# A change to a kernel

A Trainium2 kernel in raw Bass. Each change is traced through the code before it is run; then its result is given, and at the end why.

## The inputs

From the reference program:

~~~python
kernel_name = 'mk_audio_tower_d1_tok_aud1d512_r4_2ed2b3'
~~~

The reference program's inputs, by name, type and shape:

~~~text
x: float32 [64, 5000]
L0_tok_weight: float32 [16, 5000, 128]
L0_tok_bias: float32 [16, 128]
L0_tok_mask: float32 [5000, 128]
L0_attn_W_dq: float32 [128, 64]
L0_attn_W_uq: float32 [64, 128]
L0_attn_W_qr: float32 [64, 16]
L0_attn_W_dkv: float32 [128, 85]
L0_attn_W_ukv: float32 [85, 256]
L0_attn_W_kr: float32 [128, 16]
L0_attn_W_o: float32 [128, 128]
L0_attn_q_ln_g: float32 [64]
L0_attn_q_ln_b: float32 [64]
L0_attn_kv_ln_g: float32 [85]
L0_attn_kv_ln_b: float32 [85]
L0_ffn_gate_w: float32 [64, 128]
L0_ffn_w1: float32 [64, 128, 64]
L0_ffn_w3: float32 [64, 128, 64]
L0_ffn_w2: float32 [64, 64, 128]
L0_ffn_sw1: float32 [128, 128]
L0_ffn_sw3: float32 [128, 128]
L0_ffn_sw2: float32 [128, 128]
~~~

## The kernel

This version passes the check below. Parts that the changes do not touch are left out, as marked.

~~~python
import math
from contextlib import ExitStack
import numpy as np
import concourse.bass as bass
from concourse import mybir
ALU = mybir.AluOpType
ACT = mybir.ActivationFunctionType
AX = mybir.AxisListType
F32 = mybir.dt.float32
BF16 = mybir.dt.bfloat16
U32 = mybir.dt.uint32
I32 = mybir.dt.int32
P = 128
B, S, G, D = 64, 16, 5000, 128
NCH = 2 * B * (S // 2) // P
GC = G // P
GREM = G - GC * P
UC = GC // 3
UNITS = 6
RING = 2 * UNITS
NH, DH, R = 8, 16, 2
DK = DH + R
QP, KVP, RD = D // 2, 2 * D // 3, D // 8
E, H = 64, 64
SLOTS = 64
PAIRS = E // 2
PG = 4
GROUPS = PAIRS // PG
ROUTE_SCALE = 2.5
CAP = 256
POOL_UNIT = 2
EPS = 1e-5
NEG = -3.0e38
SCALE = 1.0 / math.sqrt(DK)
FAR = 100000.0
C_ID, C_IOTA, C_COS, C_SIN, C_W = 0, 128, 192, 208, 224
M_BEFORE, M_UPTO, M_SAME, M_W = 0, P, 2 * P, 3 * P
def shape_constants():
    c = np.zeros((P, C_W), np.float32)
    c[:, C_ID:C_ID + P] = np.eye(P)
    c[:, C_IOTA:C_IOTA + E] = np.arange(E)
    c[:, C_COS:C_COS + S] = np.cos(np.arange(S))
    c[:, C_SIN:C_SIN + S] = np.sin(np.arange(S))
    return c
def order_masks():
    half, batch = np.arange(P) // B, np.arange(P) % B
    m = np.zeros((P, M_W), np.float32)
    m[:, M_BEFORE:M_BEFORE + P] = batch[:, None] < batch[None, :]
    m[:, M_UPTO:M_UPTO + P] = batch[:, None] <= batch[None, :]
    m[:, M_SAME:M_SAME + P] = batch[:, None] * 2 + half[:, None] < batch[None, :] * 2 + half[None, :]
    return m
def tower_kernel(nc, x, tok_w, tok_b, tok_mask, W_dq, W_uq, W_qr, W_dkv, W_ukv, W_kr, W_o,
                 q_ln_g, q_ln_b, kv_ln_g, kv_ln_b, gate_w, w1, w3, w2, sw1, sw3, sw2, consts, masks, out):
    with ExitStack() as ctx:
        def sb(name, shape, dt=F32):
            return ctx.enter_context(nc.sbuf_tensor(name, shape, dt))
        def sem(name):
            return ctx.enter_context(nc.semaphore(name))
        xs_dram = nc.dram_tensor("expert_inputs", (E * SLOTS, D), F32, kind="Internal").ap()
        ys_dram = nc.dram_tensor("expert_outputs", (E * SLOTS, D), F32, kind="Internal").ap()
        bank = [ctx.enter_context(nc.psum_tensor(f"bank{i}", [P, 512], F32)) for i in range(8)]
# ... lines 62 to 68 left out
        ltri = sb("ltri", [P, P], BF16)
        ones = sb("ones", [P, P], BF16)
# ... lines 71 to 74 left out
        woT = sb("woT", [P, D])
        gwT = sb("gwT", [P, E])
# ... lines 77 to 79 left out
        half = sb("half", [P, 2])
        hres = sb("hres", [P, NCH, D])
        xf = sb("xf", [P, NCH, D])
        xfT = sb("xfT", [P, NCH * P])
        xnT = sb("xnT", [P, P])
        stats = sb("stats", [P, 4, 6])
        mv = sb("mv", [P, 4, 2])
        rstd = sb("rstd", [P, 4])
        qkn = sb("qkn", [P, QP + KVP])
# ... lines 89 to 97 left out
        top = sb("top", [P, NCH, 8])
        topi = sb("topi", [P, NCH, 8], U32)
        ew = sb("ew", [P, 3, NCH, 2])
        wts = sb("wts", [P, NCH, 2])
        msel = sb("msel", [P, E], BF16)
        flag = sb("flag", [P, 2])
        flag_i = sb("flag_i", [P, 1], I32)
        msum = sb("msum", [P, NCH, E], BF16)
        rank = sb("rank", [P, 2])
        slot = sb("slot", [P, NCH, 2])
        far = sb("far", [P, 2])
        s_idx = sb("scatter_index", [P, NCH, 2], U32)
        g_idx = sb("gather_index", [P, NCH, 2], U32)
        wrem = w2p[0:GREM + 1, 0:S, :]
        def ring_view(a, n):
            return ring[:, a:a + n]
# ... lines 114 to 124 left out
        sw2s = ring_view(17152, D)
        xst = w13[0:B].rearrange("p e a h -> p (e a h)")[:, 0:G]
        wo, gw, mrem = hres[:, NCH - 1, :], hres[:, NCH - 2, :], hres[:, NCH - 3, :]
        xn, oT = qkn[:, 0:D], xnT
        rjunk = prod[:, 0:2 * E].rearrange("p (k e) -> p k e", k=2)
        m_in = ring_view(0, M_W)
        m_bf = ring_view(512, M_W // 2).bitcast(BF16)
# ... lines 132 to 137 left out
        ident = cst[:, C_ID:C_ID + P]
        iota = cst[:, C_IOTA:C_IOTA + E]
# ... lines 140 to 147 left out
        s_xTp, s_xTs, s_wTp, s_wT, s_rope = (sem("x_transposed"), sem("xT_copied"), sem("w_transposed"),
                                             sem("wT_copied"), sem("rope_turned"))
        s_masked, s_pmask, s_remm, s_tok = sem("piece_masked"), sem("unit_masked_pool"), sem("rem_masked"), sem("third_summed")
        s_hres, s_var, s_rstd = sem("h_kept"), sem("variance"), sem("rstd")
        s_xn, s_xnT, s_xnTs, s_proj = sem("xn"), sem("xn_transposed"), sem("xnT_copied"), sem("projected")
        s_qkn, s_qkT, s_qkTs, s_qkv, s_kv = (sem("qk_normed"), sem("qk_transposed"), sem("qkT_copied"), sem("qkv"),
                                             sem("qkv_copied"))
        s_sc, s_p, s_o, s_oT, s_oTs, s_att = (sem("scores"), sem("probs"), sem("heads"), sem("o_transposed"),
                                              sem("oT_copied"), sem("attended"))
        s_xf, s_xfT, s_xfTs, s_gate = sem("xf"), sem("xf_transposed"), sem("xfT_copied"), sem("gate_logits")
        s_sel, s_count, s_rank, s_slot, s_scat = (sem("selected"), sem("counted_before"), sem("ranked"), sem("slots"),
                                                  sem("scattered"))
        s_top, s_exp, s_gidx = sem("top2"), sem("top2_exp"), sem("gather_slots")
# ... lines 161 to 177 left out
        def pool_masks(j, q):
            return q == POOL_UNIT and j < NCH - 1
        def pieces(j):
            return [(q, a, b) for q in range(UNITS) if not pool_masks(j, q) for a, b in ((0, 7), (7, UC))]
        def pieces_until(j, q):
            return sum(len(pieces(i)) for i in range(j)) + sum(u <= q for u, _, _ in pieces(j))
        def unit(j, q, a=0, b=UC):
            r = (j % 2) * UNITS + q
            return ring[:, (r * UC + a) * D:(r * UC + b) * D]
        block = ctx.enter_context(nc.Block())
        @block.sync
        def _(sp):
            for j in range(NCH):
                for q in range(UNITS):
                    t, par = q // 2, q % 2
                    if j == 0 and par == 0:
                        sp.dma_start(mask[:, t * UC * D:(t + 1) * UC * D],
                                     tm[:, t * UC * D:(t + 1) * UC * D]).then_inc(s_mask[t], 16)
                    if j >= 2:
                        sp.wait_ge(s_tok, 3 * (j - 2) + t + 1)
                    sp.dma_start(unit(j, q), tw[2 * j + par, :, t * UC * D:(t + 1) * UC * D]).then_inc(
                        s_ring[(j % 2) * UNITS + q], 16)
                    if j == 0 and q == 0:
                        sp.dma_start(xst, x).then_inc(s_x, 16)
                    if j == 0 and q == UNITS - 1:
                        sp.dma_start(wrem[0:GREM], tok_w[:, GC * P:G, :].rearrange("e g n -> g e n")).then_inc(s_rem, 16)
                        sp.dma_start(wrem[GREM:GREM + 1], tok_b.rearrange("(a e) n -> a e n", a=1)).then_inc(s_rem, 16)
                        sp.dma_start(mrem[0:GREM, :], tok_mask[GC * P:G, :]).then_inc(s_mrem, 16)
            sp.wait_ge(s_xTp, 5)
            sp.dma_start(w13[:, :, 0, :], w1.rearrange("e d h -> d e h")).then_inc(s_w13, 16)
            sp.dma_start(w13[:, :, 1, :], w3.rearrange("e d h -> d e h")).then_inc(s_w13, 16)
            sp.wait_ge(s_tok, 3 * NCH)
            sp.dma_start(sw13[:, 0, :], sw1).then_inc(s_sw, 16)
            sp.dma_start(sw13[:, 1, :], sw3).then_inc(s_sw, 16)
            sp.dma_start(sw2s, sw2).then_inc(s_sw, 16)
            for par in range(2):
                sp.dma_start(w2p[64 * par:64 * par + 64], w2[par::2].rearrange("i h d -> h i d")).then_inc(s_w2, 16)
            sp.wait_ge(s_scat, 16 * 2 * NCH)
            for i in range(4):
                sp.dma_start(xs[:, 8 * i:8 * i + 8, :],
                             xs_dram[1024 * i:1024 * (i + 1), :].rearrange("(i p) d -> p i d", p=P)).then_inc(s_xs[i], 16)
            for g in range(GROUPS):
                sp.wait_ge(s_ys, g + 1)
                sp.dma_start(ys_dram[512 * g:512 * (g + 1), :].rearrange("(i p) d -> p i d", p=P),
                             ys[:, PG * g:PG * g + PG, :]).then_inc(s_yout, 16)
            def write_out():
                for i in range(NCH // 2):
                    sp.wait_ge(s_fin, 2 * i + 2)
                    for par in range(2):
                        sp.dma_start(out[:, 4 * i + par:4 * i + 4:2, :],
                                     fin[64 * par:64 * par + 64, 2 * i:2 * i + 2, :]).then_inc(s_out, 16)
            write_out()
            sp.wait_ge(s_out, 16 * NCH)
            full = sp.value_load(flag_i[0:1, 0:1], min_val=0, max_val=1)
            with sp.If(full == 1):
                sp.wait_ge(s_yout, 16 * GROUPS)
                sp.dma_start(m_in, masks).then_inc(s_fm, 16)
                sp.wait_ge(s_facc, 1 + NCH * PAIRS)
                for par in range(2):
                    sp.dma_start(out[:, par::2, :], fin[64 * par:64 * par + 64]).then_inc(s_out, 16)
                sp.wait_ge(s_out, 16 * (NCH + 2))
        @block.gpsimd
        def _(pool):
            pool.memset(prod[:, 0:2048], 0.0).then_inc(s_zsrc, 1)
            pool.memset(half[:], -0.5).then_inc(s_pool, 1)
            pool.wait_ge(s_ones, 1)
            pool.affine_select(out=ltri[:], in_=ones[:], pattern=[[1, P]], compare_op=ALU.is_ge, fill=0.0,
                               base=-1, channel_multiplier=-1).then_inc(s_ltri, 1)
            pool.wait_ge(s_pool, 1)
            def root(n, w):
                pool.wait_ge(s_var, n)
                pool.tensor_tensor(rstd[:, 0:w], mv[:, 0:w, 1], half[:, 0:w], ALU.pow).then_inc(s_rstd, 1)
            def mask_unit(j):
                if j < NCH - 1:
                    q = POOL_UNIT
                    pool.wait_ge(s_ring[(j % 2) * UNITS + q], 16 * (j // 2 + 1))
                    if j == 0:
                        pool.wait_ge(s_mask[q // 2], 16)
                    pool.tensor_tensor(unit(j, q), unit(j, q), mask[:, (q // 2) * UC * D:(q // 2 + 1) * UC * D],
                                       ALU.mult).then_inc(s_pmask, 1)
            mask_unit(0)
            for j in range(NCH):
                root(3 * j + 1, 1)
                root(3 * j + 2, 2)
                mask_unit(j + 1)
                root(3 * j + 3, 1)
                if j == 0:
                    pool.wait_ge(s_zero, 32)
                pool.wait_ge(s_slot, j + 1)
                for k in range(2):
                    pool.indirect_dma_start(
                        out=xs_dram, out_offset=bass.IndirectOffsetOnAxis(ap=s_idx[:, j, k:k + 1], axis=0),
                        in_=xf[:, j, :], in_offset=None, bounds_check=E * SLOTS - 1, oob_is_err=False).then_inc(s_scat, 16)
            pool.wait_ge(s_gidx, 1)
            pool.wait_ge(s_yout, 16 * GROUPS)
            for j in range(NCH):
                for k in range(2):
                    pool.indirect_dma_start(
                        out=yg[:, 2 * j + k, :], out_offset=None, in_=ys_dram,
                        in_offset=bass.IndirectOffsetOnAxis(ap=g_idx[:, j, k:k + 1], axis=0),
                        bounds_check=E * SLOTS - 1, oob_is_err=False).then_inc(s_yg[j], 16)
        @block.scalar
        def _(act):
# ... lines 281 to 301 left out
            act.wait_ge(s_wTp, 1)
            act.copy(woT[:], bank[7][:, 0:D]).then_inc(s_wT, 1)
            act.copy(gwT[:], bank[7][:, D:D + E]).then_inc(s_wT, 1)
            def keep_h(j):
                act.wait_ge(s_tok, 3 * j + 3)
                act.copy(hres[:, j, :], bank[j % 2][:, 0:D]).then_inc(s_hres, 1)
                act.wait_ge(s_xnT, j + 1)
                act.copy(xnT[:], bank[2][:, 0:P]).then_inc(s_xnTs, 1)
            def copy_qkv(j):
                act.wait_ge(s_qkT, j + 1)
                act.activation(cqT[0:QP, :], bank[2][0:QP, 0:P], ACT.Identity, bias=lnp[0:QP, 1:2], scale=lnp[0:QP, 0:1])
                act.activation(ckvT[0:KVP, :], bank[2][0:KVP, P:2 * P], ACT.Identity,
                               bias=lnp[0:KVP, 3:4], scale=lnp[0:KVP, 2:3]).then_inc(s_qkTs, 1)
                act.copy(kcat[:, 2 * j:2 * j + 2, :, DH:DK].rearrange("p a h r -> p a r h"),
                         bank[5][:, 0:2 * RD].rearrange("p (a r h) -> p a r h", a=2, r=R))
                act.wait_ge(s_qkv, j + 1)
                act.copy(qcat[:, :, 0:DH], bank[3][:, 0:D].rearrange("p (h d) -> p h d", d=DH))
                act.copy(qcat[:, :, DH:DK].rearrange("p h r -> p r h"), bank[3][:, D:D + RD].rearrange("p (r h) -> p r h", r=R))
                act.copy(kcat[:, 2 * j:2 * j + 2, :, 0:DH],
                         bank[4][:].rearrange("p (a f) -> p a f", a=2)[:, :, 0:D].rearrange("p a (h d) -> p a h d", d=DH)
                         ).then_inc(s_kv, 1)
                act.copy(vcat[:, 2 * j:2 * j + 2, :],
                         bank[4][:].rearrange("p (a f) -> p a f", a=2)[:, :, D:2 * D]).then_inc(s_kv, 1)
            def probs(j):
                n = 2 * j + 2
                act.wait_ge(s_sc, j + 1)
                act.activation(sc[:, 0, 0:n * NH], sc[:, 1, 0:n * NH], ACT.Exp, scale=SCALE).then_inc(s_p, 1)
            def copy_oT(j):
                act.wait_ge(s_oT, j + 1)
                act.copy(oT[:], bank[2][:, 256:384]).then_inc(s_oTs, 1)
            def copy_xfT(j):
                act.wait_ge(s_xfT, j + 1)
                act.copy(xfT[:, P * j:P * j + P], bank[2][:, 384:512]).then_inc(s_xfTs, 1)
            act.wait_ge(s_qw, 16 * 6)
            for j in range(NCH):
                keep_h(j)
                copy_qkv(j)
                probs(j)
                copy_oT(j)
                copy_xfT(j)
            act.wait_ge(s_top, NCH)
            act.activation(ew[:, 0], top[:, :, 0:2], ACT.Exp, scale=-1.0).then_inc(s_exp, 1)
            for i in range(2):
                act.wait_ge(s_sh1, i + 1)
                act.activation(ssil[i], bank[2 + 2 * i][:], ACT.Silu).then_inc(s_ssil, 1)
            def silu(g):
                act.wait_ge(s_m1, g + 1)
                if g >= 2:
                    act.wait_ge(s_hm, g - 1)
                act.activation(sil[g % 2], bank[2 + g % 2][:].rearrange("p (i f) -> p i f", f=2 * H)[:, :, 0:H],
                               ACT.Silu).then_inc(s_sil, 1)
            def copy_midT(g):
                act.wait_ge(s_t2, g + 1)
                if g >= 2:
                    act.wait_ge(s_m2, g - 1)
                act.copy(hT[g % 2], bank[4 + g % 2][:]).then_inc(s_hT, 1)
            def copy_y(g):
                act.wait_ge(s_m2, g + 1)
                act.copy(ys[:, PG * g:PG * g + PG, :], bank[6 + g % 2][:].rearrange("p (i d) -> p i d", d=D)).then_inc(s_ys, 1)
# ... lines 361 to 378 left out
        def _(pe):
# ... lines 380 to 390 left out
            def sum_genes(j, t, a, b):
                for par in range(2):
                    q = 2 * t + par
                    if pool_masks(j, q):
                        pe.wait_ge(s_pmask, j + 1)
                    else:
                        pe.wait_ge(s_masked, pieces_until(j, q))
                if t == 0 and a == 0 and j >= 2:
                    pe.wait_ge(s_hres, j - 1)
                for c in range(a, b):
                    for par in range(2):
                        last = pe.matmul(bank[j % 2][64 * par:64 * par + 64, 0:D], xT[:, (UC * t + c) * B:(UC * t + c + 1) * B],
                                         unit(j, 2 * t + par, c, c + 1), start=(t == 0 and c == 0), stop=False)
                if t == 2:
                    if j == 0:
                        pe.wait_ge(s_remm, 1)
                        pe.wait_ge(s_rem, 32)
                    for par in range(2):
                        last = pe.matmul(bank[j % 2][64 * par:64 * par + 64, 0:D], xrem[0:GREM + 1, :],
                                         wrem[:, 2 * j + par, :], start=False, stop=True)
                if b == UC:
                    last.then_inc(s_tok, 1)
            def project(j):
                pe.wait_ge(s_xn, j + 1)
                if j >= 1:
                    pe.wait_ge(s_xfTs, j)
                pe.transpose(bank[2][:, 0:P], xn, ident).then_inc(s_xnT, 1)
                pe.wait_ge(s_xnTs, j + 1)
                if j >= 1:
                    pe.wait_ge(s_xf, j)
                    pe.wait_ge(s_kv, 2 * j)
                pe.matmul(bank[3][:, 0:QP + KVP], xnT[:], wproj[:], start=True, stop=True).then_inc(s_proj, 1)
                for par in range(2):
                    for hf in range(2):
                        pe.matmul(bank[5][64 * hf:64 * hf + 64, RD * par:RD * par + RD], xnT[:, 64 * par:64 * par + 64],
                                  wkr[:, 2 * j + par].rearrange("p r h -> p (r h)"), start=True, stop=True)
            def qkv(j):
                pe.wait_ge(s_qkn, j + 1)
                pe.transpose(bank[2][0:QP, 0:P], qkn[:, 0:QP], ident)
                pe.transpose(bank[2][0:KVP, P:2 * P], qkn[:, QP:], ident).then_inc(s_qkT, 1)
                pe.wait_ge(s_qkTs, j + 1)
                for hf in range(2):
                    pe.matmul(bank[3][64 * hf:64 * hf + 64, D:D + RD], cqT[0:QP, 64 * hf:64 * hf + 64],
                              wqr[0:QP, 2 * j + hf].rearrange("p r h -> p (r h)"), start=True, stop=True)
                pe.matmul(bank[3][:, 0:D], cqT[0:QP, :], wuq[0:QP, :], start=True, stop=True)
                for par in range(2):
                    for hf in range(2):
                        last = pe.matmul(bank[4][64 * hf:64 * hf + 64, 256 * par:256 * par + 256],
                                         ckvT[0:KVP, 64 * par:64 * par + 64], wukv[0:KVP, :], start=True, stop=True)
                last.then_inc(s_qkv, 1)
            def attend(j):
                pe.wait_ge(s_o, j + 1)
                pe.transpose(bank[2][:, 256:384], o[:, 1, :], ident).then_inc(s_oT, 1)
                pe.wait_ge(s_oTs, j + 1)
                pe.matmul(bank[5][:, D:2 * D], oT[:], woT[:], start=True, stop=True).then_inc(s_att, 1)
            def gate(j):
                pe.wait_ge(s_xf, j + 1)
                pe.transpose(bank[2][:, 384:512], xf[:, j, :], ident).then_inc(s_xfT, 1)
                pe.wait_ge(s_xfTs, j + 1)
                if j >= 1:
                    pe.wait_ge(s_slot, j)
                pe.matmul(bank[6][:, 0:E], xfT[:, P * j:P * j + P], gwT[:], start=True, stop=True).then_inc(s_gate, 1)
            def rank_tokens(j):
                pe.wait_ge(s_sel, j + 1)
                last = pe.matmul(bank[7][:, 0:E], ltri[:], msel[:], start=True, stop=(j == 0))
                if j >= 1:
                    pe.wait_ge(s_count, j)
                    last = pe.matmul(bank[7][:, 0:E], ones[:], msum[:, j - 1, :], start=False, stop=True)
                last.then_inc(s_rank, 1)
            for j in range(NCH + 1):
                if j == 1:
                    pe.wait_ge(s_wT, 2)
                    pe.wait_ge(s_ltri, 1)
                    pe.wait_ge(s_rope, 2)
                    pe.wait_ge(s_qw, 16 * 6)
                    pe.wait_ge(s_pw, 16 * 4)
                if j >= 1:
                    project(j - 1)
                if j < NCH:
                    sum_genes(j, 0, 0, 7)
                if j >= 1:
                    qkv(j - 1)
                if j < NCH:
                    sum_genes(j, 0, 7, UC)
                if j >= 1:
                    attend(j - 1)
                if j < NCH:
                    sum_genes(j, 1, 0, 7)
                if j >= 1:
                    gate(j - 1)
                if j < NCH:
                    sum_genes(j, 1, 7, UC)
                if j >= 1:
                    rank_tokens(j - 1)
                if j < NCH:
                    sum_genes(j, 2, 0, UC)
            pe.wait_ge(s_sw, 48)
            for i in range(2):
                for a in range(2):
                    last = pe.matmul(bank[2 + 2 * i + a][:], sw13[:, a, :], xfT[:, 512 * i:512 * i + 512], start=True, stop=True)
                last.then_inc(s_sh1, 1)
            pe.wait_ge(s_slot, NCH)
            pe.wait_ge(s_count, NCH)
            pe.matmul(bank[0][:, 0:E], ones[:], msum[:, NCH - 1, :], start=True, stop=True).then_inc(s_total, 1)
# ... lines 495 to 500 left out
            def turn_xs(g):
                if g % 2 == 0:
                    pe.wait_ge(s_xs[g // 2], 16)
                if g == 0:
                    pe.wait_ge(s_flag, 1)
                if g >= 2:
                    pe.wait_ge(s_xsT, g - 1)
                for i in range(PG):
                    last = pe.transpose(bank[g % 2][:, i * P:(i + 1) * P], xs[:, PG * g + i, :], ident)
                last.then_inc(s_t1, 1)
# ... lines 511 to 524 left out
            def turn_mid(g):
                pe.wait_ge(s_hm, g + 1)
                if g >= 2:
                    pe.wait_ge(s_hT, g - 1)
                for i in range(PG):
                    last = pe.transpose(bank[4 + g % 2][:, i * P:(i + 1) * P], hm[g % 2][:, i, :], ident)
                last.then_inc(s_t2, 1)
            def down(g):
                pe.wait_ge(s_hT, g + 1)
                if g == 0:
                    pe.wait_ge(s_w2, 32)
                    pe.wait_ge(s_shared, 2)
                if g >= 2:
                    pe.wait_ge(s_ys, g - 1)
                for i in range(PG):
                    last = pe.matmul(bank[6 + g % 2][:, i * D:(i + 1) * D], hT[g % 2][:, i * P:(i + 1) * P],
                                     w2p[:, PG * g + i, :], start=True, stop=True)
                last.then_inc(s_m2, 1)
# ... lines 543 to 553 left out
            with pe.If(full == 1):
# ... lines 555 to 563 left out
                with pe.Fori(0, PAIRS) as i:
                    for j in range(NCH):
# ... lines 566 to 572 left out
                        pe.matmul(bank[2][:, 0:D], f_midT, w2p[:].rearrange("p i d -> p (i d)")[:, bass.ds(i * D, D)],
                                  start=True, stop=True).then_inc(s_f2, 1)
        @block.vector
        def _(dve):
            chain = [0]
            norms = [0]
            def mark(ins):
                chain[0] += 1
                ins.then_inc(s_dve, 1)
            def marked():
                dve.wait_ge(s_dve, chain[0])
            def then(ins):
                mark(ins)
                marked()
            dve.memset(ones[:], 1.0).then_inc(s_ones, 1)
            dve.memset(xrem[0:GREM + 1, :], 1.0).then_inc(s_onesx, 1)
            def turn_rope():
                dve.wait_ge(s_cst, 16)
                dve.wait_ge(s_pw, 64)
                for n, w, wr in ((P, wkr, 0), (QP, wqr, 1)):
                    win = rope_in[0:n, wr, :].rearrange("p (a h r) -> p a r h", a=1, r=R)
                    x1, x2 = (win[:, :, r, :].to_broadcast([n, S, NH]) for r in range(R))
                    cos, sin = (cst[0:n, c:c + S].rearrange("p (s a) -> p s a", a=1).to_broadcast([n, S, NH])
                                for c in (C_COS, C_SIN))
                    tmp = sc[0:n, 0, 0:S * NH].rearrange("p (s h) -> p s h", h=NH)
                    tmp2 = sc[0:n, 1, 0:S * NH].rearrange("p (s h) -> p s h", h=NH)
                    if wr:
                        dve.wait_ge(s_rope, 1)
                    mark(dve.tensor_tensor(w[0:n, :, 0, :], x1, cos, ALU.mult))
                    mark(dve.tensor_tensor(tmp, x2, sin, ALU.mult))
                    mark(dve.tensor_tensor(w[0:n, :, 1, :], x2, cos, ALU.mult))
                    mark(dve.tensor_tensor(tmp2, x1, sin, ALU.mult))
                    marked()
                    dve.tensor_tensor(w[0:n, :, 0, :], w[0:n, :, 0, :], tmp, ALU.subtract)
                    dve.tensor_tensor(w[0:n, :, 1, :], w[0:n, :, 1, :], tmp2, ALU.add).then_inc(s_rope, 1)
            def mask_piece(j, n):
                if j == NCH or n >= len(pieces(j)):
                    return
                q, a, b = pieces(j)[n]
                dve.wait_ge(s_ring[(j % 2) * UNITS + q], 16 * (j // 2 + 1))
                if j == 0 and q % 2 == 0:
                    dve.wait_ge(s_mask[q // 2], 16)
                m = (q // 2) * UC
                dve.tensor_tensor(unit(j, q, a, b), unit(j, q, a, b), mask[:, (m + a) * D:(m + b) * D],
                                  ALU.mult).then_inc(s_masked, 1)
            def aggregate(n):
                for i in range(n):
                    mark(dve.bn_aggr(mv[:, i, :], stats[:, i, :]))
                marked()
                dve.tensor_scalar(mv[:, 0:n, 1], mv[:, 0:n, 1], EPS, None, ALU.add).then_inc(s_var, 1)
                norms[0] += 1
            def norm(out, v, i):
                return dve.tensor_scalar(out, v, mv[:, i, 0:1], rstd[:, i:i + 1], ALU.subtract, ALU.mult)
            def scores(j):
                n, f = 2 * j + 2, NH * DK
                dve.wait_ge(s_kv, 2 * j + 1)
                if j == 0:
                    dve.wait_ge(s_zero, 32)
                pr = prod[:, 0:n * f].rearrange("p (s f) -> p s f", f=f)
                then(dve.tensor_tensor(pr, kcat[:, 0:n].rearrange("p s h d -> p s (h d)"),
                                       qcat[:].rearrange("p (a h) d -> p a (h d)", a=1).to_broadcast([P, n, f]), ALU.mult))
                then(dve.tensor_reduce(sc[:, 0, 0:n * NH], prod[:, 0:n * f].rearrange("p (s d) -> p s d", d=DK), AX.X, ALU.add))
                then(dve.memset(sc[0:64, 0, (n - 1) * NH:n * NH], NEG))
                sv = sc[:, 0, 0:n * NH].rearrange("p (s h) -> p s h", h=NH)
                then(dve.tensor_reduce(mx[:, 0, :], sv.rearrange("p s h -> p h s"), AX.X, ALU.max))
                dve.tensor_tensor(sc[:, 1, 0:n * NH].rearrange("p (s h) -> p s h", h=NH), sv,
                                  mx[:, 0:1, :].to_broadcast([P, n, NH]), ALU.subtract).then_inc(s_sc, 1)
            def heads(j):
                n = 2 * j + 2
                dve.wait_ge(s_p, j + 1)
                dve.wait_ge(s_kv, 2 * j + 2)
                pv = sc[:, 0, 0:n * NH].rearrange("p (s h) -> p s h", h=NH)
                mark(dve.tensor_reduce(mx[:, 1, :], pv.rearrange("p s h -> p h s"), AX.X, ALU.add))
                pr = prod[:, 0:n * D].rearrange("p (f d) -> p f d", d=DH)
                then(dve.tensor_tensor(pr, vcat[:, 0:n, :].rearrange("p s (h d) -> p (s h) d", d=DH),
                                       sc[:, 0, 0:n * NH].rearrange("p (f a) -> p f a", a=1).to_broadcast([P, n * NH, DH]), ALU.mult))
                mark(dve.reciprocal(mx[:, 2, :], mx[:, 1, :]))
                then(dve.tensor_reduce(o[:, 0, :], prod[:, 0:n * D].rearrange("p (s f) -> p f s", f=D), AX.X, ALU.add))
                dve.tensor_tensor(o[:, 1, :].rearrange("p (h d) -> p h d", d=DH), o[:, 0, :].rearrange("p (h d) -> p h d", d=DH),
                                  mx[:, 2, :].rearrange("p (h a) -> p h a", a=1).to_broadcast([P, NH, DH]), ALU.mult).then_inc(s_o, 1)
            for c in range(NCH + 1):
                j = c - 1
                mask_piece(c, 0)
                if c >= 1:
                    dve.wait_ge(s_hres, j + 1)
                    mark(dve.bn_stats(stats[:, 0, :], hres[:, j, :]))
                mask_piece(c, 1)
                if c >= 1:
                    marked()
                    aggregate(1)
                mask_piece(c, 2)
                if c >= 1:
                    dve.wait_ge(s_rstd, norms[0])
                    norm(xn, hres[:, j, :], 0).then_inc(s_xn, 1)
                mask_piece(c, 3)
                if c == 0:
                    turn_rope()
                if c >= 1:
                    dve.wait_ge(s_proj, j + 1)
                    mark(dve.bn_stats(stats[:, 0, :], bank[3][:, 0:QP]))
                    mark(dve.bn_stats(stats[:, 1, :], bank[3][:, QP:QP + KVP]))
                    marked()
                    aggregate(2)
                mask_piece(c, 4)
                if c >= 1:
                    dve.wait_ge(s_rstd, norms[0])
                    norm(qkn[:, 0:QP], bank[3][:, 0:QP], 0)
                    norm(qkn[:, QP:], bank[3][:, QP:QP + KVP], 1).then_inc(s_qkn, 1)
                mask_piece(c, 5)
                mask_piece(c, 6)
                if c >= 1:
                    scores(j)
                mask_piece(c, 7)
                if c >= 1:
                    heads(j)
                mask_piece(c, 8)
                if c >= 1:
                    dve.wait_ge(s_att, j + 1)
                    then(dve.tensor_tensor(hres[:, j, :], hres[:, j, :], bank[5][:, D:2 * D], ALU.add))
                    then(dve.bn_stats(stats[:, 0, :], hres[:, j, :]))
                    aggregate(1)
                mask_piece(c, 9)
                if c >= 1:
                    dve.wait_ge(s_rstd, norms[0])
                    norm(xf[:, j, :], hres[:, j, :], 0).then_inc(s_xf, 1)
                mask_piece(c, 10)
                if c >= 1:
                    dve.wait_ge(s_gate, j + 1)
                    then(dve.max(top[:, j, :], bank[6][:, 0:E]))
                    if j >= 1:
                        dve.wait_ge(s_rank, j)
                    dve.tensor_scalar(msel[:], bank[6][:, 0:E], top[:, j, 1:2], None, ALU.is_ge).then_inc(s_sel, 1)
                    dve.max_index(topi[:, j, :], top[:, j, :], bank[6][:, 0:E]).then_inc(s_top, 1)
                    dve.wait_ge(s_sel, j + 1)
                    if j >= 1:
                        dve.wait_ge(s_count, j)
                        dve.tensor_tensor(msum[:, j, :], msum[:, j - 1, :], msel[:], ALU.add).then_inc(s_count, 1)
                    else:
                        dve.tensor_copy(msum[:, 0, :], msel[:]).then_inc(s_count, 1)
                mask_piece(c, 11)
                if c == 0:
                    dve.wait_ge(s_rem, 32)
                    dve.wait_ge(s_mrem, 16)
                    dve.tensor_tensor(wrem[0:GREM], wrem[0:GREM],
                                      mrem[0:GREM, :].rearrange("p (a n) -> p a n", a=1).to_broadcast([GREM, S, D]),
                                      ALU.mult).then_inc(s_remm, 1)
                if c >= 1:
                    dve.wait_ge(s_rank, j + 1)
                    dve.wait_ge(s_top, j + 1)
                    for k in range(2):
                        mark(dve.scalar_tensor_tensor(rjunk[:, k], iota, topi[:, j, k:k + 1], bank[7][:, 0:E],
                                                      ALU.is_equal, ALU.mult, accum_out=rank[:, k:k + 1]))
                    marked()
                    mark(dve.scalar_tensor_tensor(slot[:, j, :], topi[:, j, 0:2], float(SLOTS), rank[:], ALU.mult, ALU.add))
                    mark(dve.tensor_scalar(far[:], rank[:], float(SLOTS), FAR, ALU.is_ge, ALU.mult))
                    marked()
                    dve.tensor_tensor(s_idx[:, j, :], slot[:, j, :], far[:], ALU.add).then_inc(s_slot, 1)
            dve.tensor_scalar(g_idx[:], slot[:], float(E * SLOTS - 1), None, ALU.min).then_inc(s_gidx, 1)
            dve.wait_ge(s_tok, 3 * NCH)
            for i in range(2):
# ... lines 733 to 751 left out
            def copy_xsT(g):
                dve.wait_ge(s_t1, g + 1)
                if g >= 2:
                    dve.wait_ge(s_m1, g - 1)
                dve.tensor_copy(xsT[g % 2], bank[g % 2][:]).then_inc(s_xsT, 1)
# ... lines 757 to 813 left out
_INS = ['x', 'L0_tok_weight', 'L0_tok_bias', 'L0_tok_mask', 'L0_attn_W_dq', 'L0_attn_W_uq', 'L0_attn_W_qr', 'L0_attn_W_dkv',
        'L0_attn_W_ukv', 'L0_attn_W_kr', 'L0_attn_W_o', 'L0_attn_q_ln_g', 'L0_attn_q_ln_b', 'L0_attn_kv_ln_g',
        'L0_attn_kv_ln_b', 'L0_ffn_gate_w', 'L0_ffn_w1', 'L0_ffn_w3', 'L0_ffn_w2', 'L0_ffn_sw1', 'L0_ffn_sw3', 'L0_ffn_sw2']
_OUTS = [((B, S, D), 'float32')]
def kernel(**inputs):
# ... lines 819 to 824 left out
    for name in _INS:
        a = _np.ascontiguousarray(inputs[name])
        arrays[f"in_{name}_dram"] = a
        args.append(nc.dram_tensor(f"in_{name}_dram", a.shape, _mybir.dt.from_np(a.dtype), kind="ExternalInput").ap())
    for name, c in (("consts_dram", shape_constants()), ("masks_dram", order_masks())):
        arrays[name] = c
        args.append(nc.dram_tensor(name, c.shape, _mybir.dt.from_np(c.dtype), kind="ExternalInput").ap())
    for i, (shape, dtype) in enumerate(_OUTS):
        dt = _mybir.dt.from_np(_np.dtype(dtype))
        args.append(nc.dram_tensor(f"out_{i}_dram", shape, dt, kind="ExternalOutput").ap())
# ... lines 835 to 839 left out
~~~

## The check

Each version is built for the chip and then run in the instruction-level simulator with its race detector on. The run must end, and the outputs must be finite and agree with the reference within bounds. A version can fail by a data race, a semaphore race, a deadlock, NaN or inf, wrong values, a read of memory that it has not written, or a refusal by the build. The simulator fills memory that was never written with NaN and refuses most reads of bytes that still belong to an earlier tile. The race detector takes semaphore waits and drains, with what follows from them, as order. Queue order serves between TensorE's matmuls and transposes, except in the row-tile case below; on another engine it does not order a compute instruction's write after an earlier compute instruction's read, whatever the distance. It also counts as data races, when nothing orders them, two engines on one PSUM bank and 32-partition quadrant, reads included; two matmuls from different row tiles of one tiling mode into one bank and quadrant; and two Pool instructions in which different Q7 cores both read or both write the same 16 partitions, the cores being counted from each operand's start partition. A wait on an engine's compute instruction covers its earlier compute instructions. Most reads of SBUF or PSUM bytes last written under another tensor's name are refused, padding included.

## Change 1, to the kernel above

~~~diff
--- before.py
+++ after.py
@@ -28,7 +28,7 @@
 GROUPS = PAIRS // PG
 ROUTE_SCALE = 2.5
 CAP = 256
-POOL_UNIT = 2
+POOL_UNIT = 4
 EPS = 1e-5
 NEG = -3.0e38
 SCALE = 1.0 / math.sqrt(DK)
@@ -82,6 +82,7 @@
         xf = sb("xf", [P, NCH, D])
         xfT = sb("xfT", [P, NCH * P])
         xnT = sb("xnT", [P, P])
+        oT = sb("oT", [P, P])
         stats = sb("stats", [P, 4, 6])
         mv = sb("mv", [P, 4, 2])
         rstd = sb("rstd", [P, 4])
@@ -125,7 +126,7 @@
         sw2s = ring_view(17152, D)
         xst = w13[0:B].rearrange("p e a h -> p (e a h)")[:, 0:G]
         wo, gw, mrem = hres[:, NCH - 1, :], hres[:, NCH - 2, :], hres[:, NCH - 3, :]
-        xn, oT = qkn[:, 0:D], xnT
+        xn = qkn[:, 0:D]
         rjunk = prod[:, 0:2 * E].rearrange("p (k e) -> p k e", k=2)
         m_in = ring_view(0, M_W)
         m_bf = ring_view(512, M_W // 2).bitcast(BF16)
@@ -148,7 +149,9 @@
         s_xTp, s_xTs, s_wTp, s_wT, s_rope = (sem("x_transposed"), sem("xT_copied"), sem("w_transposed"),
                                              sem("wT_copied"), sem("rope_turned"))
         s_masked, s_pmask, s_remm, s_tok = sem("piece_masked"), sem("unit_masked_pool"), sem("rem_masked"), sem("third_summed")
-        s_hres, s_var, s_rstd = sem("h_kept"), sem("variance"), sem("rstd")
+        s_hres = sem("h_kept")
+        s_var_h, s_var_qk, s_var_h2 = sem("variance_h"), sem("variance_qk"), sem("variance_h2")
+        s_rstd_h, s_rstd_qk, s_rstd_h2 = sem("rstd_h"), sem("rstd_qk"), sem("rstd_h2")
         s_xn, s_xnT, s_xnTs, s_proj = sem("xn"), sem("xn_transposed"), sem("xnT_copied"), sem("projected")
         s_qkn, s_qkT, s_qkTs, s_qkv, s_kv = (sem("qk_normed"), sem("qk_transposed"), sem("qkT_copied"), sem("qkv"),
                                              sem("qkv_copied"))
@@ -244,9 +247,9 @@
             pool.affine_select(out=ltri[:], in_=ones[:], pattern=[[1, P]], compare_op=ALU.is_ge, fill=0.0,
                                base=-1, channel_multiplier=-1).then_inc(s_ltri, 1)
             pool.wait_ge(s_pool, 1)
-            def root(n, w):
+            def root(s_var, n, a, b, s_rstd):
                 pool.wait_ge(s_var, n)
-                pool.tensor_tensor(rstd[:, 0:w], mv[:, 0:w, 1], half[:, 0:w], ALU.pow).then_inc(s_rstd, 1)
+                pool.tensor_tensor(rstd[:, a:b], mv[:, a:b, 1], half[:, 0:b - a], ALU.pow).then_inc(s_rstd, 1)
             def mask_unit(j):
                 if j < NCH - 1:
                     q = POOL_UNIT
@@ -255,12 +258,16 @@
                         pool.wait_ge(s_mask[q // 2], 16)
                     pool.tensor_tensor(unit(j, q), unit(j, q), mask[:, (q // 2) * UC * D:(q // 2 + 1) * UC * D],
                                        ALU.mult).then_inc(s_pmask, 1)
-            mask_unit(0)
-            for j in range(NCH):
-                root(3 * j + 1, 1)
-                root(3 * j + 2, 2)
-                mask_unit(j + 1)
-                root(3 * j + 3, 1)
+            for c in range(NCH + 2):
+                if 1 <= c <= NCH:
+                    root(s_var_h, c, 0, 1, s_rstd_h)
+                    root(s_var_qk, c, 1, 3, s_rstd_qk)
+                if c >= 2:
+                    root(s_var_h2, c - 1, 3, 4, s_rstd_h2)
+                mask_unit(c)
+                j = c - 2
+                if j < 0:
+                    continue
                 if j == 0:
                     pool.wait_ge(s_zero, 32)
                 pool.wait_ge(s_slot, j + 1)
@@ -305,6 +312,7 @@
             def keep_h(j):
                 act.wait_ge(s_tok, 3 * j + 3)
                 act.copy(hres[:, j, :], bank[j % 2][:, 0:D]).then_inc(s_hres, 1)
+            def copy_xnT(j):
                 act.wait_ge(s_xnT, j + 1)
                 act.copy(xnT[:], bank[2][:, 0:P]).then_inc(s_xnTs, 1)
             def copy_qkv(j):
@@ -328,17 +336,22 @@
                 act.activation(sc[:, 0, 0:n * NH], sc[:, 1, 0:n * NH], ACT.Exp, scale=SCALE).then_inc(s_p, 1)
             def copy_oT(j):
                 act.wait_ge(s_oT, j + 1)
-                act.copy(oT[:], bank[2][:, 256:384]).then_inc(s_oTs, 1)
+                act.copy(oT[:], bank[6][:, 0:P]).then_inc(s_oTs, 1)
             def copy_xfT(j):
                 act.wait_ge(s_xfT, j + 1)
-                act.copy(xfT[:, P * j:P * j + P], bank[2][:, 384:512]).then_inc(s_xfTs, 1)
+                act.copy(xfT[:, P * j:P * j + P], bank[6][:, 256:384]).then_inc(s_xfTs, 1)
             act.wait_ge(s_qw, 16 * 6)
-            for j in range(NCH):
-                keep_h(j)
-                copy_qkv(j)
-                probs(j)
-                copy_oT(j)
-                copy_xfT(j)
+            for c in range(1, NCH + 2):
+                if c <= NCH:
+                    keep_h(c - 1)
+                    copy_xnT(c - 1)
+                if c >= 2:
+                    probs(c - 2)
+                    copy_oT(c - 2)
+                if c <= NCH:
+                    copy_qkv(c - 1)
+                if c >= 2:
+                    copy_xfT(c - 2)
             act.wait_ge(s_top, NCH)
             act.activation(ew[:, 0], top[:, :, 0:2], ACT.Exp, scale=-1.0).then_inc(s_exp, 1)
             for i in range(2):
@@ -412,12 +425,9 @@
                     last.then_inc(s_tok, 1)
             def project(j):
                 pe.wait_ge(s_xn, j + 1)
-                if j >= 1:
-                    pe.wait_ge(s_xfTs, j)
                 pe.transpose(bank[2][:, 0:P], xn, ident).then_inc(s_xnT, 1)
                 pe.wait_ge(s_xnTs, j + 1)
                 if j >= 1:
-                    pe.wait_ge(s_xf, j)
                     pe.wait_ge(s_kv, 2 * j)
                 pe.matmul(bank[3][:, 0:QP + KVP], xnT[:], wproj[:], start=True, stop=True).then_inc(s_proj, 1)
                 for par in range(2):
@@ -440,50 +450,48 @@
                 last.then_inc(s_qkv, 1)
             def attend(j):
                 pe.wait_ge(s_o, j + 1)
-                pe.transpose(bank[2][:, 256:384], o[:, 1, :], ident).then_inc(s_oT, 1)
+                pe.transpose(bank[6][:, 0:P], o[:, 1, :], ident).then_inc(s_oT, 1)
                 pe.wait_ge(s_oTs, j + 1)
-                pe.matmul(bank[5][:, D:2 * D], oT[:], woT[:], start=True, stop=True).then_inc(s_att, 1)
+                pe.matmul(bank[6][:, P:P + D], oT[:], woT[:], start=True, stop=True).then_inc(s_att, 1)
             def gate(j):
                 pe.wait_ge(s_xf, j + 1)
-                pe.transpose(bank[2][:, 384:512], xf[:, j, :], ident).then_inc(s_xfT, 1)
+                pe.transpose(bank[6][:, 256:384], xf[:, j, :], ident).then_inc(s_xfT, 1)
                 pe.wait_ge(s_xfTs, j + 1)
                 if j >= 1:
                     pe.wait_ge(s_slot, j)
-                pe.matmul(bank[6][:, 0:E], xfT[:, P * j:P * j + P], gwT[:], start=True, stop=True).then_inc(s_gate, 1)
+                pe.matmul(bank[7][:, 0:E], xfT[:, P * j:P * j + P], gwT[:], start=True, stop=True).then_inc(s_gate, 1)
             def rank_tokens(j):
                 pe.wait_ge(s_sel, j + 1)
-                last = pe.matmul(bank[7][:, 0:E], ltri[:], msel[:], start=True, stop=(j == 0))
+                pe.wait_ge(s_top, j + 1)
+                last = pe.matmul(bank[7][:, E:2 * E], ltri[:], msel[:], start=True, stop=(j == 0))
                 if j >= 1:
                     pe.wait_ge(s_count, j)
-                    last = pe.matmul(bank[7][:, 0:E], ones[:], msum[:, j - 1, :], start=False, stop=True)
+                    last = pe.matmul(bank[7][:, E:2 * E], ones[:], msum[:, j - 1, :], start=False, stop=True)
                 last.then_inc(s_rank, 1)
-            for j in range(NCH + 1):
-                if j == 1:
+            for c in range(NCH + 2):
+                if c == 1:
                     pe.wait_ge(s_wT, 2)
                     pe.wait_ge(s_ltri, 1)
                     pe.wait_ge(s_rope, 2)
                     pe.wait_ge(s_qw, 16 * 6)
                     pe.wait_ge(s_pw, 16 * 4)
-                if j >= 1:
-                    project(j - 1)
-                if j < NCH:
-                    sum_genes(j, 0, 0, 7)
-                if j >= 1:
-                    qkv(j - 1)
-                if j < NCH:
-                    sum_genes(j, 0, 7, UC)
-                if j >= 1:
-                    attend(j - 1)
-                if j < NCH:
-                    sum_genes(j, 1, 0, 7)
-                if j >= 1:
-                    gate(j - 1)
-                if j < NCH:
-                    sum_genes(j, 1, 7, UC)
-                if j >= 1:
-                    rank_tokens(j - 1)
-                if j < NCH:
-                    sum_genes(j, 2, 0, UC)
+                if 1 <= c <= NCH:
+                    project(c - 1)
+                if c >= 2:
+                    attend(c - 2)
+                if 1 <= c <= NCH:
+                    qkv(c - 1)
+                if c < NCH:
+                    sum_genes(c, 0, 0, UC)
+                if c >= 2:
+                    gate(c - 2)
+                if c < NCH:
+                    sum_genes(c, 1, 0, 7)
+                if c >= 2:
+                    rank_tokens(c - 2)
+                if c < NCH:
+                    sum_genes(c, 1, 7, UC)
+                    sum_genes(c, 2, 0, UC)
             pe.wait_ge(s_sw, 48)
             for i in range(2):
                 for a in range(2):
@@ -575,7 +583,6 @@
         @block.vector
         def _(dve):
             chain = [0]
-            norms = [0]
             def mark(ins):
                 chain[0] += 1
                 ins.then_inc(s_dve, 1)
@@ -606,7 +613,7 @@
                     dve.tensor_tensor(w[0:n, :, 0, :], w[0:n, :, 0, :], tmp, ALU.subtract)
                     dve.tensor_tensor(w[0:n, :, 1, :], w[0:n, :, 1, :], tmp2, ALU.add).then_inc(s_rope, 1)
             def mask_piece(j, n):
-                if j == NCH or n >= len(pieces(j)):
+                if j >= NCH or n >= len(pieces(j)):
                     return
                 q, a, b = pieces(j)[n]
                 dve.wait_ge(s_ring[(j % 2) * UNITS + q], 16 * (j // 2 + 1))
@@ -615,12 +622,11 @@
                 m = (q // 2) * UC
                 dve.tensor_tensor(unit(j, q, a, b), unit(j, q, a, b), mask[:, (m + a) * D:(m + b) * D],
                                   ALU.mult).then_inc(s_masked, 1)
-            def aggregate(n):
-                for i in range(n):
+            def aggregate(a, b, s_var):
+                for i in range(a, b):
                     mark(dve.bn_aggr(mv[:, i, :], stats[:, i, :]))
                 marked()
-                dve.tensor_scalar(mv[:, 0:n, 1], mv[:, 0:n, 1], EPS, None, ALU.add).then_inc(s_var, 1)
-                norms[0] += 1
+                dve.tensor_scalar(mv[:, a:b, 1], mv[:, a:b, 1], EPS, None, ALU.add).then_inc(s_var, 1)
             def norm(out, v, i):
                 return dve.tensor_scalar(out, v, mv[:, i, 0:1], rstd[:, i:i + 1], ALU.subtract, ALU.mult)
             def scores(j):
@@ -633,6 +639,8 @@
                                        qcat[:].rearrange("p (a h) d -> p a (h d)", a=1).to_broadcast([P, n, f]), ALU.mult))
                 then(dve.tensor_reduce(sc[:, 0, 0:n * NH], prod[:, 0:n * f].rearrange("p (s d) -> p s d", d=DK), AX.X, ALU.add))
                 then(dve.memset(sc[0:64, 0, (n - 1) * NH:n * NH], NEG))
+            def less_max(j):
+                n = 2 * j + 2
                 sv = sc[:, 0, 0:n * NH].rearrange("p (s h) -> p s h", h=NH)
                 then(dve.tensor_reduce(mx[:, 0, :], sv.rearrange("p s h -> p h s"), AX.X, ALU.max))
                 dve.tensor_tensor(sc[:, 1, 0:n * NH].rearrange("p (s h) -> p s h", h=NH), sv,
@@ -650,83 +658,87 @@
                 then(dve.tensor_reduce(o[:, 0, :], prod[:, 0:n * D].rearrange("p (s f) -> p f s", f=D), AX.X, ALU.add))
                 dve.tensor_tensor(o[:, 1, :].rearrange("p (h d) -> p h d", d=DH), o[:, 0, :].rearrange("p (h d) -> p h d", d=DH),
                                   mx[:, 2, :].rearrange("p (h a) -> p h a", a=1).to_broadcast([P, NH, DH]), ALU.mult).then_inc(s_o, 1)
-            for c in range(NCH + 1):
-                j = c - 1
+            def choose(j):
+                dve.wait_ge(s_gate, j + 1)
+                then(dve.max(top[:, j, :], bank[7][:, 0:E]))
+                if j >= 1:
+                    dve.wait_ge(s_rank, j)
+                dve.tensor_scalar(msel[:], bank[7][:, 0:E], top[:, j, 1:2], None, ALU.is_ge).then_inc(s_sel, 1)
+                dve.max_index(topi[:, j, :], top[:, j, :], bank[7][:, 0:E]).then_inc(s_top, 1)
+                dve.wait_ge(s_sel, j + 1)
+                if j >= 1:
+                    dve.wait_ge(s_count, j)
+                    dve.tensor_tensor(msum[:, j, :], msum[:, j - 1, :], msel[:], ALU.add).then_inc(s_count, 1)
+                else:
+                    dve.tensor_copy(msum[:, 0, :], msel[:]).then_inc(s_count, 1)
+            def place(j):
+                dve.wait_ge(s_rank, j + 1)
+                dve.wait_ge(s_top, j + 1)
+                for k in range(2):
+                    mark(dve.scalar_tensor_tensor(rjunk[:, k], iota, topi[:, j, k:k + 1], bank[7][:, E:2 * E],
+                                                  ALU.is_equal, ALU.mult, accum_out=rank[:, k:k + 1]))
+                marked()
+                mark(dve.scalar_tensor_tensor(slot[:, j, :], topi[:, j, 0:2], float(SLOTS), rank[:], ALU.mult, ALU.add))
+                mark(dve.tensor_scalar(far[:], rank[:], float(SLOTS), FAR, ALU.is_ge, ALU.mult))
+                marked()
+                dve.tensor_tensor(s_idx[:, j, :], slot[:, j, :], far[:], ALU.add).then_inc(s_slot, 1)
+            for c in range(NCH + 2):
+                a, b = c - 1, c - 2
+                project, attend = 0 <= a < NCH, b >= 0
                 mask_piece(c, 0)
-                if c >= 1:
-                    dve.wait_ge(s_hres, j + 1)
-                    mark(dve.bn_stats(stats[:, 0, :], hres[:, j, :]))
+                if attend:
+                    scores(b)
+                if project:
+                    dve.wait_ge(s_hres, a + 1)
+                    then(dve.bn_stats(stats[:, 0, :], hres[:, a, :]))
+                    aggregate(0, 1, s_var_h)
                 mask_piece(c, 1)
-                if c >= 1:
-                    marked()
-                    aggregate(1)
+                if project:
+                    dve.wait_ge(s_rstd_h, a + 1)
+                    norm(xn, hres[:, a, :], 0).then_inc(s_xn, 1)
+                if attend:
+                    less_max(b)
                 mask_piece(c, 2)
-                if c >= 1:
-                    dve.wait_ge(s_rstd, norms[0])
-                    norm(xn, hres[:, j, :], 0).then_inc(s_xn, 1)
-                mask_piece(c, 3)
                 if c == 0:
                     turn_rope()
-                if c >= 1:
-                    dve.wait_ge(s_proj, j + 1)
-                    mark(dve.bn_stats(stats[:, 0, :], bank[3][:, 0:QP]))
-                    mark(dve.bn_stats(stats[:, 1, :], bank[3][:, QP:QP + KVP]))
+                if project:
+                    dve.wait_ge(s_proj, a + 1)
+                    mark(dve.bn_stats(stats[:, 1, :], bank[3][:, 0:QP]))
+                    mark(dve.bn_stats(stats[:, 2, :], bank[3][:, QP:QP + KVP]))
                     marked()
-                    aggregate(2)
+                    aggregate(1, 3, s_var_qk)
+                if attend:
+                    heads(b)
+                if project:
+                    dve.wait_ge(s_rstd_qk, a + 1)
+                    norm(qkn[:, 0:QP], bank[3][:, 0:QP], 1)
+                    norm(qkn[:, QP:], bank[3][:, QP:QP + KVP], 2).then_inc(s_qkn, 1)
+                mask_piece(c, 3)
                 mask_piece(c, 4)
-                if c >= 1:
-                    dve.wait_ge(s_rstd, norms[0])
-                    norm(qkn[:, 0:QP], bank[3][:, 0:QP], 0)
-                    norm(qkn[:, QP:], bank[3][:, QP:QP + KVP], 1).then_inc(s_qkn, 1)
+                if attend:
+                    dve.wait_ge(s_att, b + 1)
+                    then(dve.tensor_tensor(hres[:, b, :], hres[:, b, :], bank[6][:, P:P + D], ALU.add))
+                    then(dve.bn_stats(stats[:, 3, :], hres[:, b, :]))
+                    aggregate(3, 4, s_var_h2)
                 mask_piece(c, 5)
+                if attend:
+                    dve.wait_ge(s_rstd_h2, b + 1)
+                    norm(xf[:, b, :], hres[:, b, :], 3).then_inc(s_xf, 1)
                 mask_piece(c, 6)
-                if c >= 1:
-                    scores(j)
                 mask_piece(c, 7)
-                if c >= 1:
-                    heads(j)
+                if attend:
+                    choose(b)
                 mask_piece(c, 8)
-                if c >= 1:
-                    dve.wait_ge(s_att, j + 1)
-                    then(dve.tensor_tensor(hres[:, j, :], hres[:, j, :], bank[5][:, D:2 * D], ALU.add))
-                    then(dve.bn_stats(stats[:, 0, :], hres[:, j, :]))
-                    aggregate(1)
-                mask_piece(c, 9)
-                if c >= 1:
-                    dve.wait_ge(s_rstd, norms[0])
-                    norm(xf[:, j, :], hres[:, j, :], 0).then_inc(s_xf, 1)
-                mask_piece(c, 10)
-                if c >= 1:
-                    dve.wait_ge(s_gate, j + 1)
-                    then(dve.max(top[:, j, :], bank[6][:, 0:E]))
-                    if j >= 1:
-                        dve.wait_ge(s_rank, j)
-                    dve.tensor_scalar(msel[:], bank[6][:, 0:E], top[:, j, 1:2], None, ALU.is_ge).then_inc(s_sel, 1)
-                    dve.max_index(topi[:, j, :], top[:, j, :], bank[6][:, 0:E]).then_inc(s_top, 1)
-                    dve.wait_ge(s_sel, j + 1)
-                    if j >= 1:
-                        dve.wait_ge(s_count, j)
-                        dve.tensor_tensor(msum[:, j, :], msum[:, j - 1, :], msel[:], ALU.add).then_inc(s_count, 1)
-                    else:
-                        dve.tensor_copy(msum[:, 0, :], msel[:]).then_inc(s_count, 1)
-                mask_piece(c, 11)
+                if attend:
+                    place(b)
+                for n in range(9, 12):
+                    mask_piece(c, n)
                 if c == 0:
                     dve.wait_ge(s_rem, 32)
                     dve.wait_ge(s_mrem, 16)
                     dve.tensor_tensor(wrem[0:GREM], wrem[0:GREM],
                                       mrem[0:GREM, :].rearrange("p (a n) -> p a n", a=1).to_broadcast([GREM, S, D]),
                                       ALU.mult).then_inc(s_remm, 1)
-                if c >= 1:
-                    dve.wait_ge(s_rank, j + 1)
-                    dve.wait_ge(s_top, j + 1)
-                    for k in range(2):
-                        mark(dve.scalar_tensor_tensor(rjunk[:, k], iota, topi[:, j, k:k + 1], bank[7][:, 0:E],
-                                                      ALU.is_equal, ALU.mult, accum_out=rank[:, k:k + 1]))
-                    marked()
-                    mark(dve.scalar_tensor_tensor(slot[:, j, :], topi[:, j, 0:2], float(SLOTS), rank[:], ALU.mult, ALU.add))
-                    mark(dve.tensor_scalar(far[:], rank[:], float(SLOTS), FAR, ALU.is_ge, ALU.mult))
-                    marked()
-                    dve.tensor_tensor(s_idx[:, j, :], slot[:, j, :], far[:], ALU.add).then_inc(s_slot, 1)
             dve.tensor_scalar(g_idx[:], slot[:], float(E * SLOTS - 1), None, ALU.min).then_inc(s_gidx, 1)
             dve.wait_ge(s_tok, 3 * NCH)
             for i in range(2):
~~~

### Trace

1. The diff in order:
- `POOL_UNIT` 2→4: Pool masks unit q=4 (third 2, par 0).
- New `oT` [P,P] F32; `oT` no longer aliases `xnT`.
- `s_var`/`s_rstd` split into h, qk and h2 pairs.
- `root` takes a semaphore pair and columns a:b of `mv`/`rstd`. Pool loop runs c=0..9, with scatter for j=c-2.
- ACT: `keep_h` split, order changed; `copy_oT` and `copy_xfT` read bank 6.
- PE: two waits leave `project`; attend moves to bank 6, gate logits to bank 7 cols 0:64, ranks to bank 7 cols 64:128; `rank_tokens` gains an `s_top` wait; loop is skewed by one.
- DVE: `scores` split into `scores`/`less_max`, `choose` and `place` become functions, loop skewed, stats slots 0 / 1-2 / 3.

2. Counts. NCH=8, UC=13. For j<7, `pieces(j)` holds 10 entries over q=0,1,2,3,5; for j=7 it holds 12. Calls n=0..8 and 9..11 cover all of them, and `j >= NCH` guards c=8,9. `s_tok` increments only at b==UC, in t=0 (0,UC), t=1 (7,UC) and t=2, so 3 per j; SP's `3 * (j - 2) + t + 1` still matches.

3. Does unit q=5 at j=0 read mask third 2 before it lands? DVE waits only for even q, and q=4 now belongs to Pool, so DVE waits only on `s_ring[5]`. SP issued the third-2 mask load earlier on the same queue, and both have 128 partitions, so both use all 16 engines. The Trainium skill states that a completion increment is a strongly ordered write that lands after every earlier write of that SDMA engine, so a full 16 on `s_ring[5]` covers the mask.

4. Deadlock, trips c=0 and c=1. At c=0 PE sums need pieces 0..9, Pool's `mask_unit(0)` and `s_remm`; DVE does all its pieces, `turn_rope` and the remainder without needing PE sums. At c=1: `keep_h(0)` needs s_tok 3, DVE norms, Pool root h 1, `project(0)`, stats, root qk 1, `s_qkn`, `qkv(0)`, ACT `copy_qkv(0)`. No `probs` at c=1. It advances.

5. Middle trip c=4 (a=3, b=2). DVE `scores(2)` needs s_kv 5, from ACT's previous trip. `s_xn` 4 frees `project(3)`; `s_xnT` frees ACT `copy_xnT(3)`; `less_max(2)` gives s_sc 3; ACT `probs(2)`; DVE takes `s_proj`, then `heads(2)` gives s_o 3; PE `attend(2)`, ACT `copy_oT(2)`, s_att 3. DVE meanwhile issues `s_qkn` before it waits for `s_att`; PE `qkv(3)` follows, ACT `copy_qkv(3)` follows `copy_oT(2)`. The orders of PE, ACT and DVE agree.

6. Same trip, remainder. Sum t=0 needs pieces 0..3, marked before the `s_att` wait. `gate(2)` needs `s_xf`, issued after piece 5. `sum_genes(4,1,0,7)` needs pieces 4..7, all before `choose(2)`. `rank_tokens(2)` needs s_sel and s_top from `choose`; `place(2)` then needs s_rank. Pieces 8,9 gate only t=2. Pool does root h 4, qk 4, h2 3, `mask_unit(4)`, then scatter 2; each precedes what depends on it. No cycle.

7. Last trips. c=8: no sums, project(7), attend(6), qkv(7), gate(6), rank(6). c=9: attend(7), gate(7), rank(7); ACT probs, oT, xfT for 7; Pool h2 8 and scatter 7. All counts reach 8.

8. Bank 2 without the `s_xfTs` wait: it now holds only xn and qk transposes. Rewriting needs `copy_qkv(a-1)` finished reading, which `pe.wait_ge(s_qkTs, j + 1)` in the previous `qkv` gave. Bank 5 without `s_xf`: only rope keys remain, read by ACT before s_kv; `pe.wait_ge(s_kv, 2 * j)` covers that, and banks 3 and 4.

9. Bank 6, three users. `copy_oT` reads, and PE writes cols 128:256 only after `s_oTs`. DVE adds after `s_att`; PE's next write is gate's transpose after `s_xf`, which follows the add. ACT reads xfT; PE waits `s_xfTs` in the same `gate`, before `attend(b+1)`. No overlap.

10. Bank 7. `choose` reads logits three times, ending at `max_index` with `s_top`; `rank_tokens` now waits `s_top`, so its write into the same bank does not meet that read. The start flag clears bits, not logits, and the ones matmul accumulates on cols 64:128. `place` reads after `s_rank`; next gate matmul waits `s_slot`. The closing line for the riskiest pair is `pe.wait_ge(s_top, j + 1)`.

11. After the loop, PE writes banks 2..5. ACT's `copy_qkv(7)` reads: `heads(7)` waits s_kv 16, then s_o 8 reaches PE in `attend(7)`. Covered.

12. SBUF reuse. `xn` overwrites `qkn`: `scores(b)` waits s_kv 2b+1, which follows PE's transposes of the old `qkn`. `qkn` over `xn`: `s_proj`. `xnT` rewrite: `s_xnT` a+1 covers PE's earlier reads. `oT` is first written by `copy_oT(0)` before PE reads it; later rewrites follow `s_oT`. `qcat` rewrite follows s_qkv(a), hence s_qkn(a), hence `scores(b)` and `heads(b)`.

13. DVE on itself. `sc[:,0]` between `scores` and `less_max` is untouched by the norm work. `stats`, `mv` and `prod` rewrites follow intervening `then`/`marked` waits covering earlier reads; `rjunk` in `place` comes after those of `choose`. `rstd` rewrites by Pool follow `s_var_*`, later in DVE order than the previous norm. `half[:, 0:b - a]` is at most 2 wide, in bounds.

14. Semaphores: each new pair has one incrementing engine and per-trip counts c, c and c-1, matched by `a + 1`, `a + 1`, `b + 1`. Four more semaphores; the total is not printed.

15. Space: `oT` adds 512 B per partition. The ring takes 79872 B; with mask, `w13`, `w2p`, xT, chunk buffers and k/v/prod the inferred large total is about 198144 B, and small tensors about 13600 B. Against about 212,800 B roughly 1,100 B remain before and 500 B after. Several allocations are left out (kernel, mid), so this is inferred and stays the residual risk.

16. Weighing: no order fault found. The riskiest new access is the rank matmul into the logits' bank, closed by the `s_top` wait; the remaining doubt is the tight SBUF sum and unseen users of the renamed items. The forecast is a pass.

Verdict before the run: it passes the check (chance of passing: 82 in 100).

### Result

The version passed the check.

## Why change 1 passed

A near version deadlocked:

~~~text
DeadlockException: Deadlock detected!
simulate(): machine quiescent with 30 timeline(s) still parked — deadlock:
  core 0 I-153: parked on SemWait { wait: SyncWait { sync_type: semaphore, id: 173, ant_name: Some("scattered"), wait_mode: sem_ge_imm, wait_value: Some(256), wait_reg: None }, receive_overhead_ns: 0 }
  core 0 I-1723: parked on SemWait { wait: SyncWait { sync_type: semaphore, id: 161, ant_name: Some("heads"), wait_mode: sem_ge_imm, wait_value: Some(8), wait_reg: None }, receive_overhead_ns: 29 }
[cut]
~~~

From that version to this one:

~~~diff
--- before.py
+++ after.py
@@ -614,5 +614,5 @@
                     dve.tensor_tensor(w[0:n, :, 1, :], w[0:n, :, 1, :], tmp2, ALU.add).then_inc(s_rope, 1)
             def mask_piece(j, n):
-                if j == NCH or n >= len(pieces(j)):
+                if j >= NCH or n >= len(pieces(j)):
                     return
                 q, a, b = pieces(j)[n]
~~~

The pass holds because the loops were skewed by one and now run to `for c in range(NCH + 2)`, so DVE calls `mask_piece` with c=8 and c=9, and `if j >= NCH or n >= len(pieces(j)):` returns for both.

The near version had `j == NCH`, which stops only c=8. At c=9 `pool_masks` is false for every q, so `pieces(9)` has 12 entries and `mask_piece(9, 0)` waits on `s_ring[6]` for 16 * (9 // 2 + 1) = 80. SP fills that slot at j=1, 3, 5 and 7 only, which gives 64. The rule is in the code: a `wait_ge` above the sum of all increments never ends.

That call stands before `scores(7)`, so `heads(7)` is never issued. The message fits: one instruction is parked on "heads" at 8, which is PE's wait in `attend(7)`, and one on "scattered" at 256 = 16 * 2 * 8, which is SP's. DVE's own parked wait lies in the cut part, so naming it is likely rather than shown.

The other risky spot is the rank matmul, which now shares bank 7 with the logits. `pe.wait_ge(s_top, j + 1)` puts it after `max_index`, DVE's last logits read, and `pe.wait_ge(s_slot, j)` keeps the next gate matmul behind `place`. The kernel without that `s_top` wait was not run.

On a chip. No chip run of this version is shown, and a pass in the simulator leaves that open.

The trace in hindsight. The forecast was right. Step 2 decided it: "`j >= NCH` guards c=8,9" is the line the near version lacks, though the step did not work out the 80 against 64 that follows without it. Steps 4 to 7 and 10 close further order risks, among them the queue orders of the skewed loops and the two uses of bank 7. No step's conclusion proves false here, but step 14 is misworded: in each new pair DVE increments the variance semaphore and Pool the rstd one, so it is each semaphore, not each pair, that has one incrementing engine. Step 15 rested on left-out allocations; its 198144 and 13600 cannot be recounted from the print. The passing build settles that `oT` fits and that four more semaphores are accepted, but not the margin. Unseen users of the renamed items caused no failure.

To carry over. When a software-pipelined loop gains an extra trip, evaluate every helper's bound guard at each new index: an equality guard lets the second extra trip through, so compare the waits it would issue with the total of the increments.
